# A change to a kernel

A Trainium2 kernel in raw Bass. Each change is traced through the code before it is run; then its result is given, and at the end why.

## The inputs

From the reference program:

~~~python
kernel_name = 'mk_perceiver_d2_seqx_r4_950e23'
~~~

The reference program's inputs, by name, type and shape:

~~~text
x: float32 [8, 64, 512]
ctx_512: float32 [8, 1601, 128]
L0_xattn_Wq: float32 [512, 512]
L0_xattn_Wkv_expand: float32 [1024, 128]
L0_xattn_Wout: float32 [512, 512]
L0_attn_w_qkv: float32 [512, 1536]
L0_attn_w_proj: float32 [512, 512]
L0_ffn_Wg: float32 [2, 512, 8]
L0_ffn_bg: float32 [2, 8]
L0_ffn_Wup: float32 [6, 512, 256]
L0_ffn_bup: float32 [6, 256]
L0_ffn_Wsw: float32 [6, 256, 256]
L0_ffn_bsw: float32 [6, 256]
L0_ffn_Wdn: float32 [6, 256, 512]
L0_ffn_bdn: float32 [6, 512]
L0_ffn_Wsu: float32 [512, 512]
L0_ffn_bsu: float32 [512]
L0_ffn_Wsa: float32 [256, 256]
L0_ffn_bsa: float32 [256]
L0_ffn_Wsd: float32 [512, 512]
L0_ffn_bsd: float32 [512]
L1_xattn_Wq: float32 [2048, 512]
L1_xattn_w_kc_q: float32 [16, 128, 384]
L1_xattn_w_kc_kv: float32 [16, 128, 128]
L1_xattn_W_qr: float32 [16, 384, 64]
L1_xattn_W_kr: float32 [16, 128, 64]
L1_xattn_Wo: float32 [512, 2048]
L1_attn_W_in: float32 [4384, 512]
L1_attn_conv_w: float32 [2304, 4]
L1_attn_conv_b: float32 [2304]
L1_attn_dt_bias: float32 [32]
L1_attn_A_log: float32 [32]
L1_attn_D_param: float32 [32]
L1_attn_norm_w: float32 [2048]
L1_attn_W_out: float32 [512, 2048]
L1_ffn_gate_w: float32 [512, 8]
L1_ffn_Wg: float32 [8, 512, 256]
L1_ffn_Wu: float32 [8, 512, 256]
L1_ffn_Wd: float32 [8, 256, 512]
L1_ffn_A: float32 [8, 512, 16]
L1_ffn_B: float32 [8, 16, 512]
~~~

## The kernel

This version passes the check below. Parts that the changes do not touch are left out, as marked.

~~~python
from contextlib import ExitStack
import numpy as np
import concourse.bass as bass
from concourse import mybir
F32 = mybir.dt.float32
F32R = mybir.dt.float32r
BF16 = mybir.dt.bfloat16
ALU = mybir.AluOpType
ACT = mybir.ActivationFunctionType
AX_X = mybir.AxisListType.X
P = 128
B, S, H = 8, 64, 512
T = B * S
FT = H // P
# ... lines 15 to 34 left out
    half = CHUNK // 2
# ... lines 36 to 57 left out
CONSTANTS, CONSTANT_COLS = offsets([
    ("ident", P), ("mean", P), ("rope", P), ("causal", S), ("upto", S), ("after", P),
# ... lines 60 to 69 left out
def shape_constants():
# ... lines 71 to 77 left out
    put("mean", np.full((P, P), 1.0 / H, np.float32))
# ... lines 79 to 101 left out
    put("lower", np.broadcast_to((e[None, :] < e[:, None]).astype(np.float32).reshape(1, -1), (P, NE * NE)))
# ... lines 103 to 112 left out
def lay_out(i):
# ... lines 114 to 211 left out
    every = lambda a: np.broadcast_to(a.reshape(1, -1), (P, a.size))
# ... lines 213 to 239 left out
def perceiver_stack(nc, x_in, ctx_first, ctx_in, weights, small_in, constants_in, rope_k_in, x_out):
    starts = plan_starts()
    last_stage = LAST_STAGE
    with ExitStack() as held:
        def sb(name, shape, dt=F32, scope=None):
            return (scope or held).enter_context(nc.sbuf_tensor(name, shape, dt))
        def sem(name):
            return held.enter_context(nc.semaphore(name))
# ... lines 248 to 253 left out
        mean_w = sb("mean_w", [P, P])
# ... lines 255 to 257 left out
        psum = held.enter_context(nc.psum_tensor("psum", [P, 8, 512], F32))
        def bank(k):
            return psum[:, k, :]
# ... lines 261 to 264 left out
        def over_batches(ap):
            return ap.unsqueeze(1).broadcast_to([P, B, S])
# ... lines 267 to 323 left out
        with ExitStack() as scope:
# ... lines 325 to 336 left out
            y_sum = sb("y_sum", [P, 2, T], F32, scope)
            y_sq = sb("y_sq", [P, 2, T], F32, scope)
            sq_sum = sb("sq_sum", [P, T], F32, scope)
            gated_pair = decay_in[:, :, :, :, :, :].rearrange("p b a g h t -> p (b a g h t)").rearrange(
                "p (k a t) -> p k a t", k=4, a=2)
        with ExitStack() as scope:
            ctx_pair = sb("ctx_pair", [P, 2, 2, T], F32R, scope)
            lat_pair = sb("lat_pair", [P, 2, 2, T], F32R, scope)
        ln_scope.close()
        with ExitStack() as scope:
            kv_t = sb("kv_t", [P, 2, 2, CTX + 1], F32R, scope)
            expo = sb("expo", [P, 2, 2, CTX + 1], F32, scope)
            expo_t = sb("expo_t", [P, 4, 2, 512], F32R, scope)
            out_c = sb("out_c", [P, 256], F32, scope)
            sb("clear_of_absorb_pair", [P, 4, 320], F32, scope)
            q_pair = sb("q_pair", [P, 2, 2, 256], F32R, scope)
            part_max = sb("part_max", [P, 2, 4], F32, scope)
            neg_m = sb("neg_m", [P, 2], F32, scope)
            part_sum = sb("part_sum", [P, 2, 2, 3], F32, scope)
            sums = sb("sums", [P, 2, 2], F32, scope)
            kv_pair = sb("kv_pair", [P, 2, 2, KT, CD], F32R, scope)
            rope_k = sb("rope_k", [P, 2, KT, CD], F32, scope)
            kv = sb("kv", [P, KT, CD], F32, scope)
            kv_turn = sb("kv_turn", [P, KT, CD], F32, scope)
            first_keys_raw = kv_turn[:, :, :].rearrange("p k d -> p (k d)")
        inputs_in, mean_set = sem("inputs_in"), sem("mean_set")
        tile_in = [sem("tile_in_0"), sem("tile_in_1"), sem("tile_in_2"), sem("tile_in_3")]
        smalls_in = sem("smalls_in")
        chunk_in = [sem("chunk_in_0"), sem("chunk_in_1")]
        quarter_in = [sem("quarter_in_0"), sem("quarter_in_1"), sem("quarter_in_2"), sem("quarter_in_3")]
        chunk_high = sem("chunk_high")
        chunk_split = sem("chunk_split")
# ... lines 369 to 375 stand in the diff
        ln_squared_late = sem("ln_squared_late")
        stored = sem("stored")
        v_done, keys_done = sem("v_done"), sem("keys_done")
        q_in, k_in, v_in = sem("q_in"), sem("k_in"), sem("v_in")
        qk_turned, rope_steps = sem("qk_turned"), sem("rope_steps")
        scores, maxed, shifted, expd = sem("scores"), sem("maxed"), sem("shifted"), sem("expd")
        prob_turned, prob_in = sem("prob_turned"), sem("prob_in")
        attended, heads_high, heads_low = sem("attended"), sem("heads_high"), sem("heads_low")
        out_done = sem("out_done")
        logits, logits_in = sem("logits"), sem("logits_in")
        gated, gate_exp = sem("gated"), sem("gate_exp")
        gate_step = sem("gate_step")
        rows_turned, rows_in = sem("rows_turned"), sem("rows_in")
        spread, spread_in = sem("spread"), sem("spread_in")
        first, second = sem("first"), sem("second")
        hid_in, hid_high, hid_low = sem("hid_in"), sem("hid_high"), sem("hid_low")
        silu_done, mid_step = sem("silu_done"), sem("mid_step")
        mid_high, mid_low = sem("mid_high"), sem("mid_low")
        lora_done, lora_in = sem("lora_done"), sem("lora_in")
        bias_set = sem("bias_set")
        mixed_out = sem("mixed_out")
        second_in, second_high, second_low = sem("second_in"), sem("second_high"), sem("second_low")
        x_kept = sem("x_kept")
        hk_done, hk_high, hk_low = sem("hk_done"), sem("hk_high"), sem("hk_low")
        absorb_high, absorb_low = sem("absorb_high"), sem("absorb_low")
        q_done = sem("q_done")
        heads_summed, inv_log, inverse, heads_scaled = sem("heads_summed"), sem("inv_log"), sem("inverse"), sem("heads_scaled")
        q_big = sem("q_big")
        q_by_cos, q_by_sin, q_rotated = sem("q_by_cos"), sem("q_by_sin"), sem("q_rotated")
# ... lines 405 to 481 left out
        def _(sp):
# ... lines 483 to 491 left out
            for region in REGIONS:
                if region[1] == starts["D1"] + 2:
                    stage, n0, at0, widths, reps = region
                    run_region(sp, (stage, n0, at0, widths, 1), load)
                    sp.wait_ge(x_ready, 4 * 3)
# ... lines 497 to 522 left out
            sp.wait_ge(x_ready, 4 * (STAGES.index(last_stage) + 1))
# ... lines 524 to 526 left out
        def _(pool):
# ... lines 528 to 538 left out
            def context_steps(b, buffer, reused):
# ... lines 540 to 550 left out
                pool.tensor_tensor(kv[:, :, :], kv[:, :, :], kv_turn[:, :, :], ALU.add).then_inc(kv_step, 1)
# ... lines 552 to 573 left out
            def first_context_steps():
                half = CD // 2
                pool.wait_ge(ctx_loaded, 16)
                for a, tiles in enumerate((slice(0, 7), slice(7, KT))):
# ... lines 578 to 586 left out
                    pool.tensor_tensor(kv[:, tiles, :], kv[:, tiles, :], kv_turn[:, tiles, :], ALU.add
# ... lines 588 to 605 left out
            def decays_low(i):
                upto = constant("upto").unsqueeze(1).unsqueeze(1).broadcast_to([P, 2, 4, S])
# ... lines 608 to 610 left out
                for half in range(2):
                    pool.tensor_tensor(decay_in[:, i % 2, 1, 2 * half:2 * half + 2, :, :], upto,
                                       a_low[:, 2 * half:2 * half + 2, 4 * i:4 * i + 4].unsqueeze(3)
                                       .broadcast_to([P, 2, 4, S]), ALU.mult).then_inc(decay_low, 1)
# ... lines 615 to 650 left out
                else:
                    steps = first_context_steps()
                    for head in range(reps):
                        run_region(pool, ("D1", n0 + 2 * head, at0 + head * sum(widths) * P, widths, 1), split)
                        if head == 2:
                            pool.wait_ge(tables_in, 16)
                        if 2 <= head < 12:
                            next(steps)
                if n0 + 3 != starts["D3"]:
                    continue
                for k in range(2):
                    pool.wait_ge(qu_high, k + 1)
                    pool.tensor_tensor(q_pair[:, k, 1, :], big[:, 256 * k:256 * k + 256],
                                       q_pair[:, k, 0, :].bitcast(F32), ALU.subtract).then_inc(qu_low, 1)
                for part in range(4):
                    first_keys_low(part)
                pool.wait_ge(keys_low, 4)
                whole(context_steps(1, 1, False))
                with pool.Fori(1, B // 2) as i:
                    for j in range(2):
                        whole(context_steps(2 * i + j, j, True))
        CB, DB, EB, FB = starts["C"], starts["D1"], starts["E"], starts["F"]
        D3B = starts["D3"]
        BB = starts["B"]
        A_OUT, B_OUT, E_OUT = 1 + FT, BB + 2 + FT, EB + 1 + IT
        SPREAD_0 = (0, GATED, 2 * GATED)
        GATE_STEPS = (16, 16, 19)
        GATE_0 = (0, 16, 32)
        GATE_SHIFTED = (4, 4, 2)
# ... lines 680 to 685 stand in the diff
            return BB + 2 + f if f else BB
        A_OUT_BANKS, B_OUT_BANKS = (3, 4, 5, 6), (0, 1, 3, 4)
        def attention_banks(u):
            return ((1, 2), (1, 2), (7, 0)) if u < FT else ((3, 4), (5, 6), (7, 2))
        ROW_CHUNKS = ((0, 400), (400, 400), (800, 400), (1200, 401))
        C_CHUNKS = 5 * NE
        def up_chunk(p, e, m):
            base = CB + C_CHUNKS * p
            if e < 3:
                return base + (((0, 1), (2, 4), (5, 7)), ((0, 1), (2, 3), (5, 6)))[p][e][m]
            return base + 5 * e - 4 + m
        def c_chunks(p, e):
            base = CB + C_CHUNKS * p
            sw = base + ((3, 6), (4, 7))[p][e] if e < 2 else base + 5 * e
            down = base + 5 * e + 8 if e < NE - 2 else base + 5 * NE - 4 + 2 * (e - NE + 2)
            return sw, down
        def turned_batch(i, k, last):
            return 2 * i + 1 if k < 3 else 2 * i + 2 if k in (4, 5, 6) and not last else None
        TURN_BANKS = (4, 5, 7)
        KEYS_BANK = 0
        FIRST_ROWS = {(0, 0): (1, 2, 0, 4), (0, 1): (5, 6, 7, 3)}
        def row_banks(unit, r):
            return FIRST_ROWS[unit, r] if isinstance(unit, int) and (unit, r) in FIRST_ROWS else (0, 1, 2, 3)
        def pair_bank(h):
            return 1 if h % 2 == 0 else 5
        def context_groups(k, last):
            order = [("exps", q) for q in range(3, 7)]
            if turned_batch(0, k, last) is not None:
                order = ([*order[:1], ("keys", 0), *order[1:]],
                         [*order[:1], ("keys", 1), order[1], ("keys", 2), *order[2:]],
                         [("keys", 3), *order])[k % 4]
            before = [("exps", q) for q in range(3)] + order
            return [(*g, TURN_BANKS[n % 3], before[n]) for n, g in enumerate(order)]
        def f_chunks(e):
            return (FB + 3 * e, FB + 3 * e + 1) if isinstance(e, int) and e < 2 else (FB + 3 * e + 1, FB + 3 * e + 2)
        HALVES = (slice(0, T // 2), slice(T // 2, T))
        def conv_bank(v, m):
            return m if v else 4 + m
        def runs(stage):
            return STAGES.index(stage) <= STAGES.index(last_stage)
        @block.tensor
        def _(pe):
            def product(out, w, act, start=False, stop=False):
                pe.matmul(out, w(0), act(0), start=start, stop=False)
                pe.matmul(out, w(0), act(1), start=False, stop=False)
                return pe.matmul(out, w(1), act(0), start=False, stop=stop)
            def tokens(pair, k):
                return lambda part: pair[:, part, k, :]
            def tile_of(slot, t):
                return lambda part: weight(slot, part, t)
            def chunk_ready(n):
                pe.wait_ge(chunk_split, n + 1)
            def open_sums():
                for m in range(FT):
                    pe.matmul(bank(4 + m), zero_b[:, 0:P], zero_b[:, :], start=True, stop=False)
# ... lines 741 to 752 stand in the diff
                else:
                    pe.wait_ge(ln_squared, 2 * k + 2 * min(k, 1) + 2 * half + pair + 1)
                for f in (2 * pair, 2 * pair + 1):
                    mm = pe.matmul(bank(LN_BANKS[k][1 + half])[:, 0:T // 2], mean_w[:, :], sq[:, f, HALVES[half]],
                                   start=f == 0, stop=f == FT - 1)
                if pair:
                    mm.then_inc(ln_var, 1)
            def layer_norm(k, first, meanwhile=None):
                if not k:
                    pe.wait_ge(mean_set, 1)
                means(k, range(first, FT))
                for half in range(2):
                    if k and not half:
                        keep_going(LN_BANKS[k][1], 6)
                    for pair in range(2):
                        square_sums(k, half, pair)
                if meanwhile is not None:
                    meanwhile()
            def half_tokens(half, f):
                return lambda part: xn[:, part, f, HALVES[half]]
            def normal_tiles(k, tiles):
                for group, (half, first_f, end_f) in enumerate(NORMAL_GROUPS):
                    pe.wait_ge(ln_high, 5 * k + group + 1)
                    for out, weights_of, _ in tiles:
                        for f in range(first_f, end_f):
                            w, act = weights_of(f), half_tokens(half, f)
                            pe.matmul(out[:, HALVES[half]], w(0), act(0), start=f == 0, stop=False)
                            pe.matmul(out[:, HALVES[half]], w(1), act(0), start=False, stop=False)
                    pe.wait_ge(ln_low, 5 * k + group + 1)
                    for out, weights_of, signal in tiles:
                        for f in range(first_f, end_f):
                            mm = pe.matmul(out[:, HALVES[half]], weights_of(f)(0), half_tokens(half, f)(1),
# ... lines 785 to 857 left out
            def out_products(n0, banks, units, tiles, heads):
                for k in heads:
                    pe.wait_ge(heads_low, 2 * (units - FT + k + 1))
                    for m in tiles:
                        product(bank(banks[m]), tile_of((n0 + m // 2) % 2, FT * (m % 2) + k), tokens(heads_out, k),
                                start=k == 0)
            def last_out_products(n0, banks, units, norm):
                for m in range(FT):
# ... lines 866 to 869 left out
                    product(bank(banks[m]), tile_of((n0 + m // 2) % 2, FT * (m % 2) + FT - 1), tokens(heads_out, FT - 1),
# ... lines 871 to 1079 left out
            if runs("D"):
# ... lines 1081 to 1157 left out
                def score_row(i, k, r, chunks=range(4)):
# ... lines 1159 to 1163 left out
                    banks = row_banks(unit, r)
                    for c in chunks:
                        if isinstance(unit, int) and (unit, r) == (1, 0):
                            pe.wait_ge(exp_done, 6 if c < 3 else 9)
                        elif banks == (0, 1, 2, 3):
# ... lines 1169 to 1173 left out
                        product(bank(banks[c])[:, 0:402],
# ... lines 1175 to 1187 left out
                def add_values(i, k, q):
                    unit, buffer = 8 * i + k, (k // 4) % 2
                    if q == 0:
# ... lines 1191 to 1194 left out
                        for r in range(2):
                            pe.transpose(bank(6)[:, 256 + P * r:256 + P * r + P],
                                         sums[:, 1, r:r + 1].broadcast_to([P, P]), constant("ident"))
                    pe.wait_ge(exp_t_low, 7 * unit + q + 1)
                    for t in range(2 * q, min(2 * q + 2, KT)):
                        rows = P if t < KT - 1 else LASTK
                        cols = slice((t % 2) * 256, (t % 2) * 256 + 256)
                        mm = product(bank(6)[:, 0:256],
                                     lambda part, t=t, rows=rows: kv_pair[0:rows, buffer, part, t, :],
                                     lambda part, rows=rows, cols=cols: expo_t[0:rows, q % 4, part, cols],
# ... lines 1205 to 1286 left out
            if runs("E"):
# ... lines 1288 to 1297 left out
                def state_scores():
                    pe.wait_ge(conv_silu, 2)
                    for g in range(G):
                        for half in range(2):
                            cols = slice((2 * g + half) * S, (2 * g + half + 1) * S)
                            mm = pe.matmul(bank(7)[half * S:(half + 1) * S, g * S:(g + 1) * S], bc_t[:, 0, cols],
                                           bc_t[:, 1, cols], start=True, stop=True)
# ... lines 1305 to 1330 left out
                def turn_inner(i):
# ... lines 1332 to 1334 left out
                    for m in range(2):
                        for g in range(G):
                            cols = slice(g * P, (g + 1) * P)
                            mm = pe.transpose(bank(4 + m)[:, cols], xs_t[:, i % 2, m, cols], constant("ident"))
# ... lines 1339 to 1352 left out
                def square_means():
                    pe.wait_ge(sq_added, IT)
                    pe.matmul(bank(4), constant("mean"), sq_sum[:, :], start=True, stop=True).then_inc(norm_sum, 1)
# ... lines 1356 to 1443 left out
        def _(act):
            def layer_norm(k):
                def squares(half, pair):
                    act.wait_ge(ln_centred, 4 * k + 2 * half + pair + 1)
                    act.activation(sq[:, 2 * pair:2 * pair + 2, HALVES[half]], xc[:, 2 * pair:2 * pair + 2, HALVES[half]],
                                   ACT.Square).then_inc(ln_squared, 1)
                def deviation(half):
                    cols = HALVES[half]
                    act.wait_ge(ln_var, 2 * k + half + 1)
                    act.activation(rstd[:, cols], bank(LN_BANKS[k][1 + half])[:, 0:T // 2], ACT.Ln, bias=eps[:, 0:1]
                                   ).then_inc(ln_log, 1)
                    act.wait_ge(ln_log, 2 * k + half + 1)
                    act.activation(rstd[:, cols], rstd[:, cols], ACT.Exp, scale=-0.5).then_inc(ln_rstd, 1)
                def high(group):
                    half, first, end = NORMAL_GROUPS[group]
                    act.wait_ge(ln_normal, 5 * k + group + 1)
                    act.copy(xn[:, 0, first:end, HALVES[half]], xc[:, first:end, HALVES[half]]).then_inc(ln_high, 1)
# ... lines 1461 to 1527 left out
            def spread_copies(p, experts, banks):
                for e in experts:
                    act.wait_ge(spread, SPREAD_0[p] + e + 1)
                    act.copy(wide_w[:, e, :], bank(banks[e])).then_inc(spread_in, 1)
# ... lines 1532 to 1586 left out
            if runs("D"):
# ... lines 1588 to 1639 left out
                def exps(i, k, r, step):
                    buffer = k % 2
                    banks = row_banks(8 * i + k, r)
                    if step == 0:
                        act.wait_ge(max_done, 2 * (8 * i + k) + r + 1)
                        act.activation(expo[:, buffer, r, 0:800].rearrange("p (c n) -> p c n", c=2),
                                       psum[:, banks[0]:banks[0] + 2, 0:400], ACT.Exp, bias=neg_m[:, r:r + 1],
                                       accum_out=part_sum[:, buffer, r, 0:1]).then_inc(exp_done, 1)
                    else:
                        at, width = ROW_CHUNKS[step + 1]
                        act.activation(expo[:, buffer, r, at:at + width], bank(banks[step + 1])[:, 0:width], ACT.Exp,
# ... lines 1651 to 1810 left out
                    gated_high(c)
                    if c < 7:
                        gated_squares(c - 1)
                    if c >= 6:
                        gated_squares(c)
                act.wait_ge(norm_sum, 1)
                act.activation(rstd[:, :], bank(4), ACT.Ln, bias=eps[:, 0:1], scale=H / INNER).then_inc(norm_log, 1)
                act.wait_ge(norm_log, 1)
                act.activation(rstd[:, :], rstd[:, :], ACT.Exp, scale=-0.5).then_inc(norm_inv, 1)
            if runs("F"):
                layer_norm(5)
                logits_copy(2)
                gate_exps(2)
                def silus_f(e):
                    for m in range(2):
                        act.wait_ge(first, e + 1) if m == 0 else act.wait_ge(chunk_used, f_chunks(e)[0] + 1)
                        act.activation(act_o[:, m, :], bank(m), ACT.Silu).then_inc(silu_done, 1)
                silus_f(0)
                act.wait_ge(chunk_used, FB + 3)
                act.copy(lora_h[:, :], bank(7)).then_inc(lora_in, 1)
                spread_copies(2, range(6), F_SPREAD_BANKS)
                act.wait_ge(mid_step, 4 * 2 * NE + 2)
                silus_f(1)
                spread_copies(2, range(6, NE), F_SPREAD_BANKS)
                with act.Fori(2, NE) as e:
                    act.wait_ge(mid_step, 4 * (2 * NE + e))
                    silus_f(e)
        @block.vector
        def _(dve):
            def low(out, value, high):
# ... lines 1841 to 1847 stand in the diff
                def late_squares():
                    dve.wait_ge(ln_centred, 4 * k + 4)
                    for pair in range(2):
                        tiles = xc[:, 2 * pair:2 * pair + 2, HALVES[1]]
                        dve.tensor_tensor(sq[:, 2 * pair:2 * pair + 2, HALVES[1]], tiles, tiles, ALU.mult
                                          ).then_inc(ln_squared_late, 1)
                def normalise(group):
                    half, first, end = NORMAL_GROUPS[group]
                    cols = HALVES[half]
                    dve.wait_ge(ln_rstd, 2 * k + half + 1)
                    tiles = xc[:, first:end, cols]
                    dve.tensor_tensor(tiles, tiles, rstd[:, cols].unsqueeze(1).broadcast_to([P, end - first, T // 2]),
                                      ALU.mult).then_inc(ln_normal, 1)
                def normal_low(group):
                    half, first, end = NORMAL_GROUPS[group]
# ... lines 1863 to 1869 stand in the diff
                    late_squares()
                if meanwhile is not None:
                    meanwhile()
                normalise(0)
                normalise(1)
                for group in range(5):
# ... lines 1876 to 1889 stand in the diff
            dve.memset(mean_w[:, :], 1.0 / H).then_inc(mean_set, 1)
            def first_inputs():
                dve.wait_ge(inputs_in, 16)
                dve.tensor_copy(first_pair[:, 0, :], first_raw[:, :]).then_inc(setup, 1)
                dve.wait_ge(setup, 3)
                low(first_pair[:, 1, :], first_raw[:, :], first_pair[:, 0, :]).then_inc(setup, 1)
                dve.wait_ge(smalls_in, 32)
                dve.tensor_copy(ident_b[:, :], constant("ident")).then_inc(setup, 1)
                dve.tensor_copy(mask_b[:, :, :], constant("causal").unsqueeze(1).broadcast_to([P, 4, S])).then_inc(setup, 1)
                for n, name in enumerate(("c_gate", "f_gate")):
                    w = small_at(name).rearrange("p (n k e) -> p n k e", k=FT, e=NE)
                    high, rest = (gate_w[:, part, 2 * n:2 * n + (2, 1)[n], :, :] for part in range(2))
                    dve.tensor_copy(high, w).then_inc(setup, 1)
                    dve.wait_ge(setup, 7 + 2 * n)
                    low(rest, w, high).then_inc(setup, 1)
            def rope_parts(f):
                for side, (out, raw) in enumerate(((q_t[:, :], q_raw), (k_t[:, 0, :], k_raw))):
                    dve.wait_ge(chunk_used, b_chunk(f) + 1) if side else dve.wait_ge(q_done, f + 1)
                    if f:
                        dve.wait_ge(scores, FT + f)
                    for to, table in ((out, "cos_b"), (raw[:, :], "sin_b")):
                        dve.tensor_tensor(by_batch(to), by_batch(bank(side)), over_batches(constant(table)),
                                          ALU.mult).then_inc(rope_steps, 1)
            def rope_sums(f):
                for side, out in enumerate((q_t[:, :], k_t[:, 0, :])):
                    dve.wait_ge(qk_turned, 2 * f + side + 1)
                    dve.tensor_tensor(out, out, bank(side), ALU.add).then_inc(rope_steps, 1)
            def attention_shifts(u):
                dve.wait_ge(scores, u + 1)
                score_blocks = [psum[:, 3 + 2 * pair:5 + 2 * pair, 0:4 * S].rearrange("p h (c k) -> p h c k", k=S)
# ... lines 1920 to 1923 left out
                for pair in range(2):
                    heads = slice(2 * pair, 2 * pair + 2)
                    dve.wait_ge(maxed, 2 * u + pair + 1)
                    dve.tensor_tensor(prob[:, u % 2, heads, :, :], score_blocks[pair],
                                      neg_max[:, heads, :].unsqueeze(3).broadcast_to([P, 2, 4, S]), ALU.add
# ... lines 1929 to 1974 left out
            def bcast(ap):
                return ap.broadcast_to([P, G, NE])
            def take_top(value, count, weights_in):
                theirs = gate_p[:, value, :, :].unsqueeze(2).broadcast_to([P, G, NE, NE])
                own = gate_s[:, value, :, :].unsqueeze(3).broadcast_to([P, G, NE, NE])
# ... lines 1980 to 1982 left out
                step(dve.tensor_tensor(ties_s[:, :, :, :], pairs_p[:, 1, :, :, :],
                                       lower.unsqueeze(1).broadcast_to([P, G, NE, NE]), ALU.mult))
                step(dve.tensor_tensor(pairs_p[:, 0, :, :, :], pairs_p[:, 0, :, :, :], ties_s[:, :, :, :], ALU.add))
                step(dve.tensor_reduce(gate_p[:, 3, :, :], pairs_p[:, 0, :, :, :], AX_X, ALU.add))
# ... lines 1987 to 1996 left out
            def gate_c(p):
# ... lines 1998 to 2001 left out
                over_tokens = bias.unsqueeze(1).broadcast_to([P, G, NE])
                step(dve.tensor_tensor(gate_p[:, 0, :, :], logit_p, over_tokens, ALU.add))
                step(dve.tensor_reduce(gate_col[:, 0, :, :], gate_p[:, 0, :, :], AX_X, ALU.max))
                step(dve.tensor_tensor(gate_s[:, 0, :, :], logit_p, over_tokens, ALU.add))
# ... lines 2006 to 2008 left out
                step(dve.tensor_reduce(gate_col[:, 1, :, :], gate_p[:, 4, :, :], AX_X, ALU.add))
                step(dve.reciprocal(gate_col[:, 2, :, :], gate_col[:, 1, :, :]))
                step(dve.tensor_tensor(gate_p[:, 5, :, 0:GATED], gate_p[:, 4, :, 0:GATED],
                                       gate_col[:, 2, :, :].broadcast_to([P, G, GATED]), ALU.mult))
                split_weights()
            def gate_f():
# ... lines 2015 to 2018 left out
                step(dve.tensor_reduce(gate_col[:, 1, :, :], gate_p[:, 2, :, :], AX_X, ALU.add))
# ... lines 2020 to 2024 left out
                step(dve.tensor_reduce(sum_p, gate_p[:, 4, :, :], AX_X, ALU.add))
# ... lines 2026 to 2083 left out
            if runs("C"):
                layer_norm(2)
                bias_in = small_at("c_down_bias", W_ROWS)
                select_in()
                dve.tensor_copy(bias_r[:, :], bias_in).then_inc(bias_set, 1)
                dve.wait_ge(bias_set, 1)
                low(bias_r[64:W_ROWS, :], bias_in[64:W_ROWS, :], bias_r[64:W_ROWS, :])
                dve.memset(wide_w[:, GATED:NE, :], 1.0)
                for p in range(2):
                    hidden_low(p, 0)
                    gate_c(p)
                    products_c(p, 0)
                    rows_copy(p)
                    hidden_low(p, 1)
                    weighted_c(p, 0)
                    middle_low(p, 0)
                    for e in range(1, NE):
                        products_c(p, e)
                        weighted_c(p, e)
                        if e < NE - 1:
                            hidden_low(p, e + 1)
                        middle_low(p, e)
                        if p and e == 2:
                            for m in range(FT):
                                dve.tensor_tensor(x[:, m, :], x[:, m, :], xc[:, m, :], ALU.add).then_inc(x_kept, 1)
                    last_chunk = CB + C_CHUNKS * (p + 1) - 1
                    for m in range(FT):
                        sum_ready(p, m, last_chunk)
                        if p == 0:
                            dve.tensor_tensor(sq[:, m, :], xc[:, m, :], bank(4 + m), ALU.add).then_inc(second_in, 1)
                            if m:
                                dve.wait_ge(second_high, m)
# ... lines 2116 to 2122 stand in the diff
            if runs("D"):
                layer_norm(3)
                cos_q = constant("cos_q").rearrange("p (k s) -> p k s", k=QT)
                sin_q = constant("sin_q").rearrange("p (k s) -> p k s", k=QT)
                def states_low(h):
                    dve.wait_ge(hk_high, h + 1)
                    low(hk_pair[:, h % 2, 1, :], bank(6 if h == 1 else 0), hk_pair[:, h % 2, 0, :]).then_inc(hk_low, 1)
                def absorb_lows(h):
                    dve.wait_ge(absorb_high, h + 1)
                    low(absorb_pair[:, h % 2, 1, :], bank(4)[:, 0:QT * P], absorb_pair[:, h % 2, 0, :]
                        ).then_inc(absorb_low, 1)
                def two_tiles(ap):
                    return ap.rearrange("p k (b s) -> p k b s", s=S)
                def two_tables(ap):
                    return ap[:, 0:2, :].unsqueeze(2).broadcast_to([P, 2, B, S])
                def pair_by_sin(h):
                    dve.wait_ge(q_big, h + 1)
                    if h:
                        dve.wait_ge(q_rotated, QT * h - 1)
                    dve.tensor_tensor(two_tiles(by_sin[:, 0:2, :]), two_tiles(psum[:, pair_bank(h):pair_bank(h) + 2, :]), two_tables(sin_q),
                                      ALU.mult).then_inc(q_by_sin, 1)
                def pair_by_cos(h):
                    dve.wait_ge(q_by_sin, 2 * h + 1)
                    dve.tensor_tensor(two_tiles(psum[:, pair_bank(h):pair_bank(h) + 2, :]), two_tiles(psum[:, pair_bank(h):pair_bank(h) + 2, :]), two_tables(cos_q),
                                      ALU.mult).then_inc(q_by_cos, 1)
                def last_by_sin(h):
                    dve.wait_ge(chunk_used, DB + 2 * h + 3)
                    if h:
                        dve.wait_ge(q_rotated, QT * h)
                    dve.tensor_tensor(by_batch(by_sin[:, 2, :]), by_batch(bank(4)),
# ... lines 2153 to 2156 left out
                def rotated(h, k):
# ... lines 2158 to 2160 left out
                    dve.tensor_tensor(tile, tile, by_sin[:, (1, 0, 2)[k], :], ALU.add).then_inc(q_rotated, 1)
# ... lines 2162 to 2198 left out
                def half_max(i, k, r, half):
                    row = 2 * (8 * i + k) + r
                    banks = row_banks(8 * i + k, r)
                    first = banks[2 * half]
                    dve.wait_ge(scored, 4 * row + 2 * half + 2)
                    if banks[2 * half + 1] == first + 1:
                        dve.tensor_reduce(part_max[:, r, half:half + 1], psum[:, first:first + 2, 0:402],
                                          mybir.AxisListType.XY, ALU.max).then_inc(max_part, 1)
                    else:
                        dve.tensor_reduce(part_max[:, r, 2:3], bank(banks[3])[:, 0:402], AX_X, ALU.max)
# ... lines 2209 to 2215 left out
                def row_scales(i, k):
                    unit = 8 * i + k
                    dve.wait_ge(exp_done, 6 * unit + 9)
                    dve.tensor_reduce(sums[:, 0, :], part_sum[:, k % 2, :, :], AX_X, ALU.add).then_inc(summed, 1)
# ... lines 2220 to 2257 left out
                        dve.tensor_tensor(big[:, bass.ds(256 * unit, 256)], out_c[:, :], bank(6)[:, 256:512],
                                          ALU.mult).then_inc(context_done, 1)
                dve.sem_inc(context_done, 1)
                for unit, r in ((0, 0), (0, 1), (1, 0)):
                    half_max(0, unit, r, 0)
                    row_max(0, unit, r)
                    if r == 1:
                        row_scales(0, 0)
                for q in range(2):
                    exp_t_in(0, 0, q, TURN_BANKS[q])
                for i in range(B // 2 - 1):
                    units(i, False)
                units(B // 2 - 1, True)
                def head_context(h, buffer):
                    dve.wait_ge(ctx_high, h + 1)
                    dve.tensor_tensor(by_batch(ctx_pair[:, buffer, 1, :]),
                                      big[:, :].rearrange("p (b c) -> p b c", b=B)[:, :, bass.ds(h * S, S)],
                                      by_batch(ctx_pair[:, buffer, 0, :]).bitcast(F32), ALU.subtract
                                      ).then_inc(ctx_low, 1)
                def latents_in(h, buffer):
                    dve.wait_ge(lat_high, h + 1)
                    low(lat_pair[:, buffer, 1, :], bank(buffer), lat_pair[:, buffer, 0, :]).then_inc(lat_low, 1)
                head_context(0, 0)
                head_context(1, 1)
                with dve.Fori(0, XH // 2 - 1) as i:
                    for j in range(2):
                        latents_in(2 * i + j, j)
                        head_context(2 * i + j + 2, j)
                for j in range(2):
# ... lines 2287 to 2293 stand in the diff
                def convolve(v, tile, m):
                    acc = by_batch(conv_acc[:, m, :])
                    for t in range(CONV_K - 1):
                        if t == 0:
                            dve.wait_ge(conv_last, 2 * v + m + 1)
                        else:
                            dve.wait_ge(conv_step, 6 * v + 3 * m + t)
                        w = CONV_K * (tile + m) + t
                        late = CONV_K - 1 - t
                        dve.scalar_tensor_tensor(out=acc[:, :, late:], in0=by_batch(bank(conv_bank(v, m)))[:, :, 0:S - late],
                                                 scalar=conv_w[:, w:w + 1], in1=acc[:, :, late:], op0=ALU.mult, op1=ALU.add
                                                 ).then_inc(conv_step, 1)
                def heads(ap):
                    return ap.rearrange("p (g h) -> p g h", h=MH)
                dt, a = heads(dt_s[:, 0, :]), heads(dt_s[:, 1, :])
                dve.tensor_copy(after_r[:, :], constant("after"))
                convolve(0, IT, 0)
                dve.wait_ge(dt_done, 1)
                dve.tensor_tensor(dt, heads(bank(2)[:, 0:G * MH]), small_at("dt_bias").unsqueeze(1).broadcast_to([P, G, MH]),
                                  ALU.add).then_inc(dt_step, 1)
                dve.wait_ge(dt_step, 1)
                dve.tensor_scalar(dt_s[:, 1, :], dt_s[:, 0, :], 0.0, None, ALU.max).then_inc(dt_step, 1)
                dve.scalar_tensor_tensor(out=dt_s[:, 2, :], in0=dt_s[:, 0, :], scalar=-1.0, in1=dt_s[:, 0, :],
                                         op0=ALU.mult, op1=ALU.min).then_inc(dt_step, 1)
                convolve(0, IT, 1)
                dve.wait_ge(dt_exp, 2)
                dve.wait_ge(dt_step, 3)
                dve.tensor_tensor(dt_s[:, 0, :], dt_s[:, 1, :], dt_s[:, 4, :], ALU.add).then_inc(dt_step, 1)
                dve.wait_ge(dt_step, 4)
                dve.wait_ge(a_exp, 1)
                dve.scalar_tensor_tensor(out=a, in0=dt, scalar=-1.0, in1=exp_a[:, :].unsqueeze(1).broadcast_to([P, G, MH]),
# ... lines 2325 to 2329 left out
                def decays(i):
                    upto = constant("upto").unsqueeze(1).unsqueeze(1).broadcast_to([P, 2, 4, S])
# ... lines 2332 to 2334 left out
                    for half in range(2):
                        dve.tensor_tensor(decay_in[:, i % 2, 0, 2 * half:2 * half + 2, :, :], upto,
                                          a_high[:, 2 * half:2 * half + 2, 4 * i:4 * i + 4].unsqueeze(3)
                                          .broadcast_to([P, 2, 4, S]), ALU.mult).then_inc(decay_ready, 1)
                def mixes(i):
                    if i:
                        dve.wait_ge(y_done, i)
                    for half in range(2):
                        dve.wait_ge(decay_exp, 2 * i + half + 1)
                        dve.tensor_tensor(mix[:, 2 * half:2 * half + 2, :, :],
                                          bank(6 + half).rearrange("p (g h t) -> p g h t", g=2, h=4),
                                          g_mask[:, 2 * half:2 * half + 2, :].unsqueeze(2).broadcast_to([P, 2, 4, S]),
                                          ALU.mult).then_inc(mixed, 1)
                def inner_by_dt(i):
                    dve.wait_ge(xs_turned, i + 1)
                    for m in range(2):
                        dve.tensor_tensor(xdt[:, :, 2 * m:2 * m + 2, :],
                                          bank(4 + m).rearrange("p (g h d) -> p g h d", g=G, h=2),
                                          dt[:, :, 4 * i + 2 * m:4 * i + 2 * m + 2].unsqueeze(3)
                                          .broadcast_to([P, G, 2, MP]), ALU.mult).then_inc(xdt_ready, 1)
                def halves(ap):
                    return ap.rearrange("p (g e t) -> p e g t", e=2, t=S)
                def outputs(i):
                    y = [psum[:, 4:6, G * S * m:G * S * (m + 1)].rearrange("p e (g t) -> p e g t", t=S) for m in range(2)]
                    dve.wait_ge(y_done, i + 1)
                    for m in range(2):
                        for half in range(2):
                            sums = bank(4 + half)[:, G * S * m:G * S * (m + 1)].rearrange("p (g t) -> p g t", t=S)
                            dve.scalar_tensor_tensor(out=sums, in0=by_parity(xs_t[:, i % 2, m, :], half),
                                                     scalar=small_at("skip")[:, 2 * i + m:2 * i + m + 1], in1=sums,
                                                     op0=ALU.mult, op1=ALU.add).then_inc(y_added, 1)
# ... lines 2366 to 2373 left out
                dve.tensor_tensor(g_mask[:, :, :], bank(7)[:, 0:G * S].rearrange("p (g t) -> p g t", g=G),
                                  constant("upto").unsqueeze(1).broadcast_to([P, G, S]), ALU.mult).then_inc(g_masked, 1)
# ... lines 2376 to 2397 left out
                def squares_added(c):
                    for kk in range(2):
                        tile = 2 * c + kk
                        dve.wait_ge(y_squared, tile + 1)
                        if tile == 0:
                            dve.tensor_copy(sq_sum[:, :], y_sq[:, 0, :]).then_inc(sq_added, 1)
                        else:
                            dve.wait_ge(sq_added, tile)
                            square = bank(4 + kk) if c >= 2 else y_sq[:, kk, :]
                            dve.tensor_tensor(sq_sum[:, :], sq_sum[:, :], square, ALU.add).then_inc(sq_added, 1)
                gated_low(0)
                outputs(IT // 2 - 2)
                gated_low(1)
                squares_added(0)
                inner_by_dt(IT // 2 - 1)
                mixes(IT // 2 - 1)
                gated_low(2)
                squares_added(1)
                outputs(IT // 2 - 1)
                for c in range(3, 8):
                    gated_low(c)
                    if c < 7:
                        squares_added(c - 1)
                    if c >= 6:
                        squares_added(c)
                dve.wait_ge(norm_inv, 1)
                for m in range(FT):
                    dve.wait_ge(e_out, m + 1) if m < FT - 1 else dve.wait_ge(chunk_used, E_OUT + 8)
                    if m >= 2:
# ... lines 2427 to 2433 stand in the diff
                dve.tensor_copy(select_lora_r[:, :], constant("select_lora", 32 + NE))
                gate_f()
                rows_copy(2)
                products_f(0)
                dve.wait_ge(lora_in, 1)
                dve.wait_ge(lora_done, 1)
                dve.tensor_tensor(lora_w[:, :], lora_h[:, :], bank(4), ALU.mult).then_inc(lora_in, 1)
                dve.wait_ge(spread_in, SPREAD_0[2] + 1)
                middle(0)
                dve.wait_ge(lora_in, 2)
                dve.tensor_copy(lora_pair[:, 0, :], lora_w[:, :]).then_inc(lora_in, 1)
                dve.wait_ge(lora_in, 3)
                low(lora_pair[:, 1, :], lora_w[:, :], lora_pair[:, 0, :]).then_inc(lora_in, 1)
                def expert_f(e):
                    products_f(e)
                    middle(e, f_chunks(e)[1] + (2 if isinstance(e, int) else 1))
                dve.wait_ge(spread_in, SPREAD_0[2] + 2)
                expert_f(1)
                dve.wait_ge(spread_in, SPREAD_0[2] + NE)
                with dve.Fori(2, NE) as e:
                    dve.wait_ge(second, 2 * NE + e + 1)
# ... lines 2455 to 2461 stand in the diff
    import concourse.bacc as bacc
    from concourse.bass_utils import run_bass_kernel_spmd
    nc = bacc.Bacc("TRN2", target_bir_lowering=False, num_devices=1)
    arrays = lay_out({name: np.asarray(a) for name, a in inputs.items()})
    order = ("x", "ctx_first", "ctx", "weights", "small", "constants", "rope_k")
    args = [nc.dram_tensor(f"in_{name}", arrays[name].shape, F32, kind="ExternalInput").ap() for name in order]
    out = nc.dram_tensor("out", (P, FT, T), F32, kind="ExternalOutput").ap()
    perceiver_stack(nc, *args, out)
    r = run_bass_kernel_spmd(nc, [{f"in_{name}": arrays[name] for name in order}], core_ids=[0])
    return np.ascontiguousarray(r.results[0]["out"].transpose(2, 1, 0).reshape(B, S, H))
~~~

## The check

Each version is built for the chip and then run in the instruction-level simulator with its race detector on. The run must end, and the outputs must be finite and agree with the reference within bounds. A version can fail by a data race, a semaphore race, a deadlock, NaN or inf, wrong values, a read of memory that it has not written, or a refusal by the build. The simulator fills memory that was never written with NaN and refuses most reads of bytes that still belong to an earlier tile.

## Change 1, to the kernel above

~~~diff
--- before.py
+++ after.py
@@ -369,7 +369,7 @@
         pool_started = sem("pool_started")
         chunk_used = sem("chunk_used")
         setup = sem("setup")
-        x_ready = sem("x_ready")
+        x_ready, x_late = sem("x_ready"), sem("x_late")
         ln_mean, ln_centred, ln_squared, ln_var = sem("ln_mean"), sem("ln_centred"), sem("ln_squared"), sem("ln_var")
         ln_log, ln_rstd, ln_normal = sem("ln_log"), sem("ln_rstd"), sem("ln_normal")
         ln_high, ln_low = sem("ln_high"), sem("ln_low")
@@ -680,6 +680,7 @@
         EARLY_BANKS = ((7, 1), (7, 6))
         C_SPREAD_BANKS = (5, 6, 4, 7, 5, 6)
         F_SPREAD_BANKS = (6, 7, 5, 6, 7, 5, 6, 7)
+        LATE_MEAN_BANKS = (7, 7, 2, 2, 2, 6)
         NORMAL_GROUPS = ((0, 0, 1), (0, 1, 2), (0, 2, 4), (1, 0, 2), (1, 2, 4))
         LN_BANKS = ((6, 4, 5), (1, 2, 7), (6, 7, 2)) + ((0, 1, 2),) * 3
         def b_chunk(f):
@@ -741,12 +742,18 @@
             def keep_going(k_bank, products):
                 for _ in range(products):
                     pe.matmul(bank(k_bank), zero_b[:, 0:P], zero_b[:, :], start=True, stop=True)
+            def mean_banks(k):
+                return LN_BANKS[k][0], LATE_MEAN_BANKS[k]
             def means(k, tiles):
                 for f in tiles:
                     pe.wait_ge(x_ready, 4 * (k - 1) + f + 1) if k else pe.wait_ge(tile_in[f], 16)
-                    mm = pe.matmul(bank(LN_BANKS[k][0]), mean_w[:, :], x[:, f, :], start=f == 0, stop=f == FT - 1)
-                if f == FT - 1:
-                    mm.then_inc(ln_mean, 1)
+                    for half in range(2):
+                        if half and k and f == FT - 1:
+                            pe.wait_ge(x_late, k)
+                        mm = pe.matmul(bank(mean_banks(k)[half])[:, HALVES[half]], mean_w[:, :], x[:, f, HALVES[half]],
+                                       start=f == 0, stop=f == FT - 1)
+                        if f == FT - 1:
+                            mm.then_inc(ln_mean, 1)
             def square_sums(k, half, pair):
                 if half and k:
                     pe.wait_ge(ln_squared_late, 2 * (k - 1) + pair + 1)
@@ -1841,7 +1848,8 @@
                 return dve.tensor_tensor(out, value, high.bitcast(F32), ALU.subtract)
             def layer_norm(k, meanwhile=None):
                 def centre(half):
-                    mean = bank(LN_BANKS[k][0])[:, HALVES[half]].unsqueeze(1).broadcast_to([P, 2, T // 2])
+                    dve.wait_ge(ln_mean, 2 * k + half + 1)
+                    mean = bank((LN_BANKS[k][0], LATE_MEAN_BANKS[k])[half])[:, HALVES[half]].unsqueeze(1).broadcast_to([P, 2, T // 2])
                     for pair in range(2):
                         dve.tensor_tensor(xc[:, 2 * pair:2 * pair + 2, HALVES[half]], x[:, 2 * pair:2 * pair + 2, HALVES[half]],
                                           mean, ALU.subtract).then_inc(ln_centred, 1)
@@ -1863,7 +1871,6 @@
                     dve.wait_ge(ln_high, 5 * k + group + 1)
                     low(xn[:, 1, first:end, HALVES[half]], xc[:, first:end, HALVES[half]],
                         xn[:, 0, first:end, HALVES[half]]).then_inc(ln_low, 1)
-                dve.wait_ge(ln_mean, k + 1)
                 centre(0)
                 centre(1)
                 if k:
@@ -1876,14 +1883,20 @@
                     normal_low(group)
                     if group < 3:
                         normalise(group + 2)
-            def add_tile(m, k):
-                dve.tensor_tensor(x[:, m, :], x[:, m, :], bank(k), ALU.add).then_inc(x_ready, 1)
+            def add_tile(m, addend, halved=False):
+                if not halved:
+                    dve.tensor_tensor(x[:, m, :], x[:, m, :], addend, ALU.add).then_inc(x_ready, 1)
+                    return
+                for half in range(2):
+                    cols = HALVES[half]
+                    dve.tensor_tensor(x[:, m, cols], x[:, m, cols], addend[:, cols], ALU.add
+                                      ).then_inc(x_late if half else x_ready, 1)
             def add_projection(stage, n0, banks):
                 for c in range(2):
                     dve.wait_ge(out_done, 2 * stage + c + 1)
-                    add_tile(2 * c, banks[2 * c])
+                    add_tile(2 * c, bank(banks[2 * c]))
                     dve.wait_ge(chunk_used, n0 + c + 1)
-                    add_tile(2 * c + 1, banks[2 * c + 1])
+                    add_tile(2 * c + 1, bank(banks[2 * c + 1]), c == 1)
             dve.memset(zero_b[:, :], 0.0).then_inc(setup, 1)
             dve.memset(eps[:, :], 1e-5).then_inc(setup, 1)
             dve.memset(ones[:, :], 1.0)
@@ -2116,7 +2129,7 @@
                                 low(xn[:, 1, m - 1, :], sq[:, m - 1, :], xn[:, 0, m - 1, :]).then_inc(second_low, 1)
                         else:
                             dve.wait_ge(x_kept, m + 1)
-                            add_tile(m, 4 + m)
+                            add_tile(m, bank(4 + m), m == FT - 1)
                     if p == 0:
                         dve.wait_ge(second_high, FT)
                         low(xn[:, 1, FT - 1, :], sq[:, FT - 1, :], xn[:, 0, FT - 1, :]).then_inc(second_low, 1)
@@ -2287,7 +2300,7 @@
                     latents_in(XH - 2 + j, j)
                 for m in range(FT):
                     dve.wait_ge(d_out, m + 1) if m < FT - 1 else dve.wait_ge(chunk_used, D3B + XH + 1)
-                    add_tile(m, 4 + m)
+                    add_tile(m, bank(4 + m), m == FT - 1)
             if runs("E"):
                 layer_norm(4)
                 conv_w = small_at("conv_w")
@@ -2427,7 +2440,7 @@
                         dve.wait_ge(x_ready, 4 * 4 + m - 1)
                     dve.tensor_tensor(y_sum[:, m % 2, :], bank(m), rstd[:, :], ALU.mult).then_inc(e_scaled, 1)
                     dve.wait_ge(e_scaled, m + 1)
-                    dve.tensor_tensor(x[:, m, :], x[:, m, :], y_sum[:, m % 2, :], ALU.add).then_inc(x_ready, 1)
+                    add_tile(m, y_sum[:, m % 2, :], m == FT - 1)
             if runs("F"):
                 layer_norm(5)
                 select_in()
@@ -2455,7 +2468,7 @@
                     expert_f(e)
                 for m in range(FT):
                     sum_ready(2, m, FB + 25)
-                    add_tile(m, 4 + m)
+                    add_tile(m, bank(4 + m))
 STAGES = ("A", "B", "C", "D", "E", "F")
 LAST_STAGE = "F"
 def kernel(**inputs):
~~~

### Trace

1. The diff, hunk by hunk.
   - Adds semaphore `x_late`.
   - Adds `LATE_MEAN_BANKS = (7, 7, 2, 2, 2, 6)`.
   - PE `means`: each tile's mean matmul is split into two 256-column products. Half 0 goes to `LN_BANKS[k][0]`, half 1 to the late bank. `ln_mean` now rises twice per norm, and half 1 of tile 3 waits `x_late >= k`.
   - DVE `centre(half)`: waits `ln_mean >= 2*k + half + 1` and reads that half's bank. The old single wait `ln_mean, k + 1` is removed.
   - `add_tile`: takes an access pattern. For tile 3 it can write two halves, the first raising `x_ready`, the second `x_late`.
   - Callers: `add_projection` (A, B), C with p=1, D, E (through `y_sum`), and F unhalved.

2. Semaphore counts. Does `x_late` reach k in time? Halved adds of tile 3 happen once per stage: A gives 1, B 2, C 3 (only under the `else` of `if p == 0`), D 4, E 5. Norms 1 to 5 wait for 1 to 5. Norm 0 skips the wait through `half and k`. `x_ready` still gets four per stage, so 4, 8, 12, 16, 20, and F's unhalved adds bring it to 24, which `sp.wait_ge(x_ready, 4 * (STAGES.index(last_stage) + 1))` needs. The final store therefore still waits for a whole tile 3. Only DVE raises `x_late`, once per stage, so each PE threshold has one meaning.

3. `ln_mean` counts. k=0 gives 1, 2; k=1 gives 3, 4; k=5 gives 11, 12. `centre(0)` for k=5 waits 11 and `centre(1)` waits 12. The PE page of the Trainium skill states that matmuls start and complete in program order, so value 11 means half 0 of the tile-3 product is finished, and all its predecessors with it.

4. Could the waits form a cycle? DVE issues both halves of tile 3 before `layer_norm`, with no wait between them in `add_tile`. PE's wait for `x_late` depends on an instruction already queued in front of `centre(0)`. PE raises `ln_mean` for half 0 before waiting for `x_late`. No edge returns from PE to the second add.

5. Same-engine read-after-write on DVE: the page on the Vector engine warns that this needs a semaphore. `centre(0)` reads `x[:, tiles, 0:256]`. Tiles 0 to 2 are covered by `x_ready` through PE, and tile 3 half 0 by the fourth `x_ready`. `ln_mean` 2k+1 carries these back. `centre(1)` reads columns 256:512; the tile-3 write there is carried by `x_late`, then `ln_mean` 2k+2. Moving the wait into `centre` loses neither edge.

6. Banks inside a norm. (early, late, var 0, var 1):
   - k=0: 6, 7, 4, 5
   - k=1: 1, 7, 2, 7
   - k=2: 6, 2, 7, 2
   - k=3 and 4: 0, 2, 1, 2
   - k=5: 0, 6, 1, 2
   DVE reads the early bank in `centre(0)` while PE writes the late bank: always different banks. While DVE reads the late bank, PE may run `keep_going(LN_BANKS[k][1], 6)` and the half-0 square sums, both in var 0, which differs from late in each row.

7. Late equals var 1 for k=1 to 4. Does the `start=f == 0` square sum of half 1 meet DVE's read of the mean? That product waits `ln_squared_late, 2 * (k - 1) + pair + 1`. Those squares are issued after `dve.wait_ge(ln_centred, 4 * k + 4)`, which needs both pairs of `centre(1)`. The mean has therefore been read before bank 7 or 2 is written again. The columns differ too (256:512 against 0:256), and clearing bits does no harm to a finished mean.

8. Accumulation groups. Two mean groups are open together across f=0 to 3. By the PSUM page, `first_mm` clears the bits of its own bank only. Early and late banks always differ, so neither start erases the other. That would have been the failure had both halves shared a bank.

9. Banks against the previous stage's tail. The late bank is written from f=0 on, while later tiles still sit in PSUM.
   - A: outputs in `(3, 4, 5, 6)`, means in 1 and 7.
   - B: outputs in `(0, 1, 3, 4)`, means in 6 and 2.
   - C and D: outputs in 4 to 7, means in 0 and 2.
   - E: outputs in banks 0 to 3, means in 0 and 6. Bank 0 is rewritten only after `x_ready` 17, hence after `bank(0)` was read into `y_sum`. Bank 2 would have held unread tile 2; bank 6 does not.

10. Are older readers of the late banks finished? Attention banks 7 (A) and 2 (B) feed the heads, and the last heads precede tile 0's `out_done`. In C, bank-2 use by the experts, if any, precedes the last down products. D's `latents_in` uses banks 0 and 1 and precedes `d_out`. In E, the last `mixes` reads 6 and 7 before the last `outputs`, `gated_low(2)` and the final `e_out`. Some PE lines using `EARLY_BANKS`, and those in `last_out_products`, are left out; nothing is concluded from them.

11. The second half-add reads its source bank after `x_ready` is complete: 6 in A, 4 in B, 7 in C and D, `y_sum` in E. Can PE overwrite it? After the fourth `x_ready`, PE's next product is tile 3 half 0 in bank 1, 6 or 0. It then blocks on `x_late`. Any later PE write, such as `open_sums` or `normal_tiles`, follows that wait in program order.

12. Others that took `x_ready` to mean a whole tile: SP waits `x_ready, 4 * 3` after part of D1. The remaining C add then touches only `x` and bank 7, which a DMA cannot reach; a scratch load would not meet it. E's second half still reads `y_sum[:, 1, :]`, and its own reuse wait (`4 * 4 + m - 1`, so 17 and 18) concerns earlier tiles. Lines 497 to 522 of SP are left out.

13. F's spread banks include 6. `spread_copies(2, ...)` comes after `layer_norm(5)` on ACT, and PE's products after norm 5 come after the half-1 square sums, which follow `centre(1)`. Norm 5 tokens in bank 6 have been consumed by then.

14. Operands. `addend[:, cols]` slices a `[P, 512]` pattern to `[P, 256]`; each add has at most one PSUM input. Matmul outputs of 256 fp32 columns stay within one bank. One semaphore more is taken of the 256 on the core, of which some are reserved.

15. Weighing: no fault was found in the printed lines. The riskiest access is the half-1 square sum reusing the late mean's bank, and `dve.wait_ge(ln_centred, 4 * k + 4)` closes it. The remaining risk is hidden use of banks 7, 2 and 6 around the norms. A pass is expected.

Verdict before the run: it passes the check (chance of passing: 86 in 100).

### Result

The version passed the check. It also gave the right result on a Trainium2 chip.

## Why change 1 passed

A near version failed with a data race:

~~~text
PsumBankConflict: PSUM bank conflict (core 0): PE WRITE(psum) and the earlier DVE READ(psum) both use PSUM bank 5, partitions 0-31, and nothing orders them: the earlier instruction is DVE instruction #8 and engine PE is only synchronized with DVE instructions through #7.
Prior Instruction I-11061 : DVE TensorTensor out=[dt.float32@xc_set+1280:[[2048, 128], [512, 2], [1, 256]]] in=[dt.float32@x_set+1280:[[2048, 128], [512, 2], [1, 256]], dt.float32@psum_set+2816:[[4096, 128], [0, 2], [1, 256]]] op=AluOpType.subtract  update:S[ln_centred]++1
[cut]
~~~

From that version to this one:

~~~diff
--- before.py
+++ after.py
@@ -681,5 +681,5 @@
         C_SPREAD_BANKS = (5, 6, 4, 7, 5, 6)
         F_SPREAD_BANKS = (6, 7, 5, 6, 7, 5, 6, 7)
-        LATE_MEAN_BANKS = (5, 7, 2, 2, 2, 6)
+        LATE_MEAN_BANKS = (7, 7, 2, 2, 2, 6)
         NORMAL_GROUPS = ((0, 0, 1), (0, 1, 2), (0, 2, 4), (1, 0, 2), (1, 2, 4))
         LN_BANKS = ((6, 4, 5), (1, 2, 7), (6, 7, 2)) + ((0, 1, 2),) * 3
~~~

The most fragile place is the first norm. At k=0 the half-1 square sums go to `LN_BANKS[0][2]`, bank 5, with `start=f == 0`. Their wait is `ln_squared, 2 * k + 2 * min(k, 1) + 2 * half + pair + 1`, which is 3 for pair 0. ACT raises the third `ln_squared` after `ln_centred` 3, so PE is ordered only behind the first of the two subtracts in `centre(1)`. The second may still be reading the late mean.

`LATE_MEAN_BANKS = (7, ...)` keeps that read in bank 7. The near version had 5 there. Its message shows a DVE read at `psum_set+2816`, which is 5*512+256, and output `xc_set+1280`, which is tile 2, column 256: the second subtract of `centre(1)`. PE was synchronised through DVE #7 only, one short of #8. The PE instruction is cut from the message; it is likely the first half-1, pair-0 square sum.

The columns are disjoint (256:512 against 0:256), but the Trainium skill's PSUM page says to guard by bank and quadrant, not by address, and the message applies the same rule. Norms 1 to 4 may share late and variance banks because `late_squares` waits `ln_centred, 4 * k + 4`; `late_squares` is called under `if k:`, so norm 0 has no such wait.

The trace in hindsight. Step 6 decided it: its row for k=0 (6, 7, 4, 5) puts the late mean and the half-1 variance in different banks. It did not say why norm 0 needs that. Step 7 covers only k=1 to 4, where `ln_centred, 4 * k + 4` closes the reuse, and step 15 named that as the riskiest access. The tighter margin was norm 0, where the wait reaches only three of four subtracts. Step 10 rested partly on left-out lines and a guess ("if any") about older users of banks 7 and 2; step 12 left SP lines open. The pass shows no conflict there in the simulator, and the chip run gave the right result.

To carry over. When a value moves to another PSUM bank that a later matmul also starts in, count for each norm index how many of the bank's readers the matmul's wait covers, because an index that takes another wait path (here k=0) may cover all but the last reader. Disjoint columns of one bank do not help.
